# A change to a kernel

A Trainium2 kernel in Tile for eight cores. Each change is traced through the code before it is run; then its result is given, and at the end why.

## The inputs

From the reference program:

~~~python
kernel_name = 'mk_decoder_postln_d1_seqx_r4_80c8ec'
~~~

The reference program's inputs, by name, type and shape, before any split over the cores:

~~~text
x: bfloat16 [2, 512, 1024]
ctx_4096: bfloat16 [2, 1024, 1024]
L0_attn_Wq: bfloat16 [1024, 32, 32]
L0_attn_bq: bfloat16 [32, 32]
L0_attn_Wk: bfloat16 [1024, 32, 8]
L0_attn_bk: bfloat16 [32, 8]
L0_attn_Wv: bfloat16 [1024, 32, 8]
L0_attn_bv: bfloat16 [32, 8]
L0_xattn_x1_scale: bfloat16 [1]
L0_xattn_x1_zp: bfloat16 [1]
L0_xattn_x2_scale: bfloat16 [1]
L0_xattn_x2_zp: bfloat16 [1]
L0_ffn_gate_w: bfloat16 [1024, 8]
L0_ffn_up_w: bfloat16 [1024, 2048]
L0_ffn_down_w: bfloat16 [2048, 1024]
L0_ffn_fc1_w: bfloat16 [1024, 512]
L0_ffn_fc2_w: bfloat16 [512, 1024]
L0_ffn_expert_w: bfloat16 [512, 512]
L0_ffn_ln_gamma: bfloat16 [1024]
L0_ffn_ln_beta: bfloat16 [1024]
~~~

## The kernel

This version passes the check below.

~~~python
import concourse.bass as bass
import concourse.tile as tile
from concourse import mybir
from concourse.libnrt import PhysicalAddress, get_dma_mask_from_physical, logical_to_physical_core_id
from concourse.masks import make_identity
BF = mybir.dt.bfloat16
F32 = mybir.dt.float32
F16 = mybir.dt.float16
ACT = mybir.ActivationFunctionType
ALU = mybir.AluOpType
AX = mybir.AxisListType
EPS = 1e-5
QD = (64, 64, 128)
def input_shard_spec():
    return {
        "x": ("core_a", ("core_b", "hbm"), None),
        "ctx_4096": ("core_a", ("core_b", "hbm"), None),
        "L0_attn_Wq": (("core_b", "hbm"), None, None),
    }
def chip(arm):
    rank = arm.logical % 8
    phys = [logical_to_physical_core_id(arm.logical - rank + r, arm.node_id_4, trn_type="TRN2") for r in range(8)]
    return rank, arm.pa.phys, phys
def send(cc, arm, dst, src, sem, done):
    rank, me, phys = chip(arm)
    mask = get_dma_mask_from_physical(me, me)
    dsts = [bass.Dst(dst, write_sem=sem.sem)]
    for r in (rank ^ 2, rank ^ 3, rank ^ 1):
        pa = PhysicalAddress.from_phys(phys[r])
        assert get_dma_mask_from_physical(me, phys[r]) == mask
        dsts.append(bass.Dst(dst, rid=pa.rid, pnc=pa.pnc, write_sem=sem.sem))
    cc.remote_dma_fused([bass.RemoteDMATransfer(dma_engine_mask=mask, srcs=[src], dsts=dsts)], local_sem=done)
    return bin(mask).count("1")
def kernel(tc: tile.TileContext, ins: dict, outs: list) -> None:
    nc = tc.nc
    pid = nc.partition_id()
    with (
        nc.allow_low_precision("bf16 activations"),
        tc.sbuf_pool(name="w", bufs=1) as wp,
        tc.sbuf_pool(name="p", bufs=2) as pp,
        tc.psum_pool(name="ps", bufs=1) as ps,
    ):
        gath = wp.tile([128, 8, 2, 512], BF, name="gath")
        wqs = [wp.tile([128, 8, n], BF, name="wqs%d" % i) for i, n in enumerate(QD)]
        c16 = [wp.tile([128, 4, 1026], F16, name="c16_%d" % i) for i in range(2)]
        order = (1, 2, 3, 4, 5, 6, 7)
        halves = {1: (7, 8), 2: (0, 1), 3: (2, 3)}
        o_d = outs[0].rearrange("b s n -> (b s) n")
        with tc.collective(replica_groups=[list(range(8))], shared_outs=[gath[:]] + [t[:] for t in wqs + c16], sems=16) as cc:
            with tc.manual_schedule():
                fin = body(tc, nc, cc, ins, wp, pp, ps, wqs, c16)
            for arm in tc.SwitchCoreId([mybir.EngineType.Pool], n=256):
                rank, me, phys = chip(arm)
                cc.wait_inc(cc.sems[9], 16, block_collective=True)
                def put(to, slot, src, sem):
                    pa = PhysicalAddress.from_phys(phys[to])
                    mask = get_dma_mask_from_physical(me, phys[to])
                    cc.remote_dma(slot, src, remote_sem=cc.sems[sem], pid=pa.pnc, routing_id=pa.rid, dma_engine_mask=mask)
                def got(frm, slot, sem):
                    n = bin(get_dma_mask_from_physical(phys[frm], me)).count("1")
                    cc.wait_inc(cc.sems[sem], n, acquire=[slot])
                whole = {4: 4, 5: 5, 6: 15, 7: 6}
                if rank == 0:
                    for r in order:
                        if r in halves:
                            for h in (1, 0):
                                got(r, gath[:, r, h, :], halves[r][1 - h])
                        else:
                            got(5 if r == 7 else r, gath[:, r, :, :], whole[r])
                elif rank in halves:
                    for h in (1, 0):
                        put(0, gath[:, rank, h, :], fin[:, h], halves[rank][1 - h])
                elif rank == 7:
                    put(5, gath[:, 7, :, :], fin, 6)
                else:
                    put(0, gath[:, rank, :, :], fin, whole[rank])
                    if rank == 5:
                        got(7, gath[:, 7, :, :], 6)
                        put(0, gath[:, 7, :, :], gath[:, 7, :, :], 6)
        o_h = o_d.rearrange("t (h n) -> t h n", h=2)
        with tc.If(pid == 0):
            for r, n, h in ((0, 1, 1), (0, 1, 0), (1, 1, 1), (1, 1, 0), (2, 2, 1), (4, 1, None), (2, 2, 0), (5, 1, None), (6, 1, None), (7, 1, None)):
                to = o_h[128 * r:128 * r + 128 * n].rearrange("(r p) h n -> p r h n", p=128)
                src = gath[:, r:r + n] if r else fin.rearrange("p (r h) n -> p r h n", r=1)
                if h is not None:
                    to, src = to[:, :, h, :], src[:, :, h, :]
                nc.sync.dma_start(out=to, in_=src)
def body(tc, nc, cc, ins, wp, pp, ps, wqs, c16):
    pe, dve, act, pool, sp = nc.tensor, nc.vector, nc.scalar, nc.gpsimd, nc.sync
    def W(shape, dt, name):
        return wp.tile(shape, dt, name=name)
    def small(n, name, dt=F32):
        return wp.tile([128, n], dt, name=name)
    def bank(tag, shape=(128, 512), dt=F32, name=None):
        return ps.tile(list(shape), dt, name=name or "ps_" + tag, tag=tag, bufs={"A": 2, "S": 2, "M": 2}.get(tag, 1))
    xs = W([128, 1024], BF, "xs")
    wq = W([128, 2, 1024], BF, "wq")
    wq_mine = [W([128, 2, n], BF, "wq_mine%d" % i) for i, n in enumerate(QD)]
    wk = W([128, 8, 256], BF, "wk")
    wv = W([128, 8, 256], BF, "wv")
    cx = W([128, 2, 1024], BF, "cx")
    cq = W([128, 2, 1026], F16, "cq")
    fc1 = W([128, 8, 512], BF, "fc1")
    gate = W([128, 8, 8], BF, "gate")
    up = W([128, 8, 2048], BF, "up")
    ew = W([128, 4, 512], BF, "ew")
    down = W([128, 16, 1024], BF, "down")
    fc2 = W([128, 4, 1024], BF, "fc2")
    rows = W([128, 1536], BF, "rows")
    sc = W([128, 4], BF, "sc")
    warm = W([128, 128], BF, "warm")
    ident = W([128, 128], BF, "ident")
    make_identity(nc, ident[:])
    dve.memset(warm[:], 0.0)
    row0 = W([128, 128], BF, "row0")
    dve.memset(row0[:], 0.0)
    dve.memset(row0[0:1, :], 1.0)
    dve.memset(rows[:, 0:1536], 0.0)
    ident16 = W([128, 128], F16, "ident16")
    ones32 = W([128, 128], F32, "ones32")
    pool.memset(ones32[:], 1.0)
    eps = W([128, 1], F32, "eps")
    dve.memset(eps[:], EPS)
    dve.tensor_copy(ident16[:], ident[:])
    act.preload_act_table_set("natural_log_exp_and_others")
    for i, n in enumerate(("L0_xattn_x1_scale", "L0_xattn_x1_zp", "L0_xattn_x2_scale", "L0_xattn_x2_zp")):
        (act if i < 2 else pool).dma_start(out=sc[:, i:i + 1], in_=ins[n][:].partition_broadcast(128))
    def row(name, at, n):
        src = ins[name]
        src = src.rearrange("(o d) h -> o (d h)", o=1) if len(src.shape) == 2 else src.rearrange("(o n) -> o n", o=1)
        sp.dma_start(out=rows[0:1, at:at + n], in_=src)
    kt = lambda w: w.rearrange("(k p) n -> p k n", p=128)
    kv = lambda w: w.rearrange("(k p) d g -> p k (d g)", p=128)
    for i in range(2):
        sp.dma_start(out=wq[:, i, :], in_=kv(ins["L0_attn_Wq"])[:, i, :])
    sp.dma_start(out=xs[:], in_=ins["x"][0])
    for i in range(2):
        sp.dma_start(out=wk[:, 4 * i:4 * i + 4, :], in_=kv(ins["L0_attn_Wk"])[:, 4 * i:4 * i + 4, :])
    row("L0_attn_bk", 1024, 256)
    row("L0_attn_bq", 0, 1024)
    junk = bank("A", name="junk")
    for _ in range(20):
        pe.matmul(junk[:, 0:128], lhsT=warm[:], rhs=warm[:], start=True, stop=True)
    wq4 = [wq[:, i, :].rearrange("p (c r) -> p c r", r=4) for i in range(2)]
    wsum = [bank("S", (128, 2, 64), name="wsum"), bank("S", (128, 192), name="wsum")]
    for i in range(2):
        for r in range(4):
            pe.matmul(wsum[0][:, i, :], lhsT=ident[:], rhs=wq4[i][:, 0:64, r], start=(r == 0), stop=(r == 3))
        if i == 0:
            for _ in range(5):
                pe.matmul(junk[:, 0:128], lhsT=warm[:], rhs=warm[:], start=True, stop=True)
    act.copy(wq_mine[0][:], wsum[0][:])
    for r in range(4):
        pe.matmul(wsum[1][:], lhsT=ident[:], rhs=wq4[1][:, 64:256, r], start=(r == 0), stop=(r == 3))
    for i, c in ((1, 0), (2, 64)):
        n = QD[i]
        act.copy(wq_mine[i][:, 1, :], wsum[1][:, c:c + n])
        dve.tensor_reduce(wq_mine[i][:, 0, :], wq4[0][:, 64 + c:64 + c + n, :], axis=AX.X, op=ALU.add)
    for arm in tc.SwitchCoreId([mybir.EngineType.Pool], n=256):
        rank = arm.logical % 8
        for i in range(3):
            slot = wqs[i][:, 2 * (rank % 4):2 * (rank % 4) + 2, :]
            n = send(cc, arm, slot, wq_mine[i][:], cc.sems[12 + i], cc.sems[9])
            cc.wait_inc(cc.sems[9], n, acquire_for_writing=[wq_mine[i][:]])
    for i in range(3):
        cc.wait_inc(cc.sems[12 + i], 64, acquire=[wqs[i][:]])
    def filler(n, tile_):
        for _ in range(n):
            pe.matmul(tile_, lhsT=warm[:], rhs=warm[:], start=True, stop=True)
    def transposed(src, dt, idn, name, evac):
        t = W([128, 8, 128], dt, "t_" + name)
        for h in range(2):
            tp = bank("TV"[h], (128, 4, 128), dt, "tp_" + name)
            for k in range(4):
                pe.transpose(tp[:, k, :], src[:, 512 * h + 128 * k:512 * h + 128 * k + 128], idn[:])
            evac(h, t[:, 4 * h:4 * h + 4, :], tp[:])
        return t
    def copy2(h, o, i):
        if h == 0:
            dve.tensor_copy(o, i)
        else:
            act.copy(o, i)
    xT = transposed(xs, BF, ident, "x", copy2)
    dve.memset(wv[0:1, 0, 0:1], 0.0)
    scf = small(4, "scf")
    dve.tensor_copy(scf[:], sc[:])
    rs = small(4, "rs")
    dve.reciprocal(rs[:], scf[:])
    offs = small(4, "offs")
    dve.tensor_scalar(out=offs[:], in0=scf[:], scalar1=1024.0, scalar2=None, op0=ALU.add)
    noff = small(1, "noff")
    act.activation(noff[:], offs[:, 1:2], ACT.Copy, scale=-1.0)
    noff2 = small(1, "noff2")
    act.activation(noff2[:], offs[:, 3:4], ACT.Copy, scale=-1.0)
    lnrs = small(1, "lnrs")
    act.activation(lnrs[:], rs[:, 0:1], ACT.Ln)
    sp.dma_start(out=wv[:], in_=kv(ins["L0_attn_Wv"]))
    row("L0_attn_bv", 1280, 256)
    sp.dma_start(out=cx[:], in_=kt(ins["ctx_4096"][0]))
    sp.dma_start(out=fc1[:], in_=kt(ins["L0_ffn_fc1_w"]))
    sp.dma_start(out=gate[:], in_=kt(ins["L0_ffn_gate_w"]))
    up_d = kt(ins["L0_ffn_up_w"])
    k_sb = W([128, 32, 8], BF, "k_sb")
    q_sb = W([128, 32, 8], BF, "q_sb")
    v_sb = W([128, 8, 32], BF, "v_sb")
    bq4 = rows[:, 0:1024].rearrange("p (c r) -> p r c", r=4)
    def kv_proj(w, b, tag):
        t = bank(tag, (128, 256), name="kv_ps")
        for k in range(8):
            pe.matmul(t[:], lhsT=xT[:, k, :], rhs=w[:, k, :], start=(k == 0), stop=False)
        pe.matmul(t[:], lhsT=row0[:], rhs=rows[:, b:b + 256], start=False, stop=True)
        return t
    filler(4, junk[:, 0:128])
    t = kv_proj(wk, 1024, "M")
    dve.tensor_copy(k_sb[:].rearrange("p e g -> p (e g)"), t[:])
    q_ps = [bank("A", (128, 64), name="q_ps"), bank("S", (128, 64), name="q_ps"), bank("S", (128, 128), name="q_ps")]
    parts = [slice(0, 64), slice(64, 128), slice(128, 256)]
    for i in range(3):
        for r in range(4):
            pe.matmul(q_ps[i][:], lhsT=row0[:], rhs=bq4[:, r, parts[i]], start=(r == 0), stop=False)
        for k in range(8):
            pe.matmul(q_ps[i][:], lhsT=xT[:, k, :], rhs=wqs[i][:, k, :], start=False, stop=(k == 7))
        act.copy(q_sb[:].rearrange("p d g -> p (d g)")[:, parts[i]], q_ps[i][:])
    y1 = [bank("M", name="y1") for _ in range(2)]
    for h in range(2):
        pe.matmul(y1[h][:], lhsT=ident[:], rhs=xs[:, 512 * h:512 * h + 512], start=True, stop=True)
    DV = GV = 6
    p1s, ss, p2s, avs = {}, {}, {}, {}
    def P1(q, dv=DV):
        p1s[q] = p1 = pp.tile([128, 8, 32, 8], BF, name="p1", tag="p1", bufs=3)
        for eng, lo, hi in ((dve, 0, dv), (pool, dv, 8)):
            n = hi - lo
            eng.tensor_tensor(
                out=p1[:, lo:hi],
                in0=q_sb[:, 8 * q + lo:8 * q + hi, None, :].broadcast_to([128, n, 32, 8]),
                in1=k_sb[:, None, :, :].broadcast_to([128, n, 32, 8]),
                op=ALU.mult,
            )
    def S(q, mid=None):
        ss[q] = s = bank("S", (128, 8, 32), name="s")
        for g in range(8):
            if g == 4 and mid:
                mid()
            pe.matmul(s[:].rearrange("p d e -> p (d e)"), lhsT=ident[:], rhs=p1s[q][:, :, :, g].rearrange("p d e -> p (d e)"), start=(g == 0), stop=(g == 7))
    nms = {}
    def NM(q):
        nms[q] = nm = pp.tile([128, 8], BF, name="nm", tag="nm")
        dve.tensor_reduce(nm[:], ss[q][:], axis=AX.X, op=ALU.max, negate=True)
    def MX(q):
        s = ss[q]
        pe.matmul(s[:], lhsT=ident[:], rhs=nms[q][:, :, None].broadcast_to([128, 8, 32]), start=False, stop=True, skip_group_check=True)
    def EX(q):
        p2s[q] = p2 = pp.tile([128, 9, 8, 32], BF, name="p2", tag="p2", bufs=3)
        act.activation(p2[:, 8], ss[q][:], ACT.Exp, scale=float(1.0 / 32 ** 0.5))
    def P2(q, parts=1):
        p2 = p2s[q]
        w = 32 // parts
        for c in range(parts):
            es = slice(w * c, w * c + w)
            for eng, lo, hi in ((pool, GV, 8), (dve, 0, GV)):
                n = hi - lo
                eng.tensor_tensor(
                    out=p2[:, lo:hi, :, es],
                    in0=p2[:, 8:9, :, es].broadcast_to([128, n, 8, w]),
                    in1=v_sb[:, lo:hi, None, es].broadcast_to([128, n, 8, w]),
                    op=ALU.mult,
                )
    def AV(q, mid=None, at=12):
        avs[q] = av = bank("VT"[q % 2], (128, 8, 9), name="av")
        for e in range(32):
            if e == at and mid:
                mid()
            pe.matmul(av[:], lhsT=ident[:], rhs=p2s[q][:, :, :, e].rearrange("p g d -> p d g"), start=(e == 0), stop=(e == 31))
    ats = {}
    def AT1(q):
        av = avs[q]
        rc = pp.tile([128, 8], F32, name="rc", tag="rc")
        dve.reciprocal(rc[:], av[:, :, 8])
        ats[q] = at = pp.tile([128, 8, 8], BF, name="at", tag="at")
        dve.tensor_tensor(out=at[:], in0=av[:, :, 0:8], in1=rc[:, :, None].broadcast_to([128, 8, 8]), op=ALU.mult)
    def AT2(q):
        at = ats[q]
        h, c = q // 2, 256 * (q % 2)
        pe.matmul(
            y1[h][:, c:c + 256], lhsT=ident[:],
            rhs=at[:].rearrange("p d g -> p (d g)")[:, :, None].broadcast_to([128, 64, 4]),
            start=False, stop=True, skip_group_check=True,
        )
    csum = small(2, "csum")
    def CC(k):
        dve.tensor_scalar(out=cx[:, k, :], in0=cx[:, k, :], scalar1=lo[:], scalar2=hi[:], op0=ALU.max, op1=ALU.min)
    def CA(k):
        act.activation(cq[:, k, 0:1024], cx[:, k, :], ACT.Identity, bias=offs[:, 3:4], scale=rs[:, 2:3], accum_out=csum[:, k:k + 1])
        act.activation(cq[:, k, 1024:1025], csum[:, k:k + 1], ACT.Identity, bias=noff2[:], scale=1.0 / 1024)
    def CS(k, then):
        for arm in tc.SwitchCoreId([mybir.EngineType.Pool], n=256):
            n = send(cc, arm, c16[k][:, arm.logical % 4, :], cq[:, k, :], cc.sems[10 + k], cc.sems[9])
            then()
            if k == 0:
                cc.wait_inc(cc.sems[9], n, acquire_for_writing=[cq[:, k, :]])
        cc.wait_inc(cc.sems[10 + k], 64, acquire=[c16[k][:]])
    st1 = W([128, 3, 6], F32, "st1")
    def mx(q):
        if q not in nms:
            NM(q)
        MX(q)
        EX(q)
    P1(0, 7)
    lo = small(1, "lo")
    dve.scalar_tensor_tensor(out=lo[:], in0=scf[:, 3:4], scalar=-1.0, in1=scf[:, 2:3], op0=ALU.mult, op1=ALU.mult)
    hi = small(1, "hi")
    dve.scalar_tensor_tensor(out=hi[:], in0=scf[:, 2:3], scalar=255.0, in1=lo[:], op0=ALU.mult, op1=ALU.add)
    P1(1)
    S(0)
    P1(2)
    t = kv_proj(wv, 1280, "A")
    act.copy(v_sb[:], t[:].rearrange("p (e g) -> p g e", g=8))
    mx(0)
    CC(0)
    CC(1)
    dve.memset(cq[:, :, 1025:1026], 1.0)
    S(1)
    P2(0)
    CA(0)
    CS(0, lambda: pool.memset(up[0:1, 0, 0:1], 0.0))
    sp.dma_start(out=up[:, :, 0:512], in_=up_d[:, :, 0:512])
    S(2, mid=lambda: mx(1))
    P1(3)
    NM(2)
    AV(0)
    P2(1)
    CA(1)
    mx(2)
    AT1(0)
    S(3)
    CS(1, lambda: pool.memset(up[0:1, 0, 512:513], 0.0))
    for c in range(1, 4):
        sp.dma_start(out=up[:, :, 512 * c:512 * c + 512], in_=up_d[:, :, 512 * c:512 * c + 512])
    gam = W([128, 1024], BF, "gam")
    bet = W([128, 1024], BF, "bet")
    sp.dma_start(out=bet[:], in_=ins["L0_ffn_ln_beta"][:].partition_broadcast(128))
    sp.dma_start(out=gam[:], in_=ins["L0_ffn_ln_gamma"][:].partition_broadcast(128))
    sp.dma_start(out=ew[:], in_=kt(ins["L0_ffn_expert_w"]))
    sp.dma_start(out=fc2[:], in_=kt(ins["L0_ffn_fc2_w"]))
    dn_d = kt(ins["L0_ffn_down_w"])
    for h in range(2):
        for c in range(2):
            sp.dma_start(out=down[:, 8 * c:8 * c + 8, 512 * h:512 * h + 512], in_=dn_d[:, 8 * c:8 * c + 8, 512 * h:512 * h + 512])
    P2(2)
    AV(1, mid=lambda: mx(3), at=26)
    AT2(0)
    AT1(1)
    P2(3)
    s12 = small(1, "s12")
    dve.tensor_tensor(out=s12[:], in0=scf[:, 0:1], in1=scf[:, 2:3], op=ALU.mult)
    s12sq = small(1, "s12sq")
    dve.tensor_tensor(out=s12sq[:], in0=s12[:], in1=s12[:], op=ALU.mult)
    AV(2, mid=lambda: AT2(1), at=20)
    AT1(2)
    dve.bn_stats(st1[:, 0, :], y1[0][:])
    AV(3, mid=lambda: AT2(2), at=26)
    dve.bn_stats(st1[:, 1, :], y1[1][:, 0:256])
    AT1(3)
    AT2(3)
    junk = bank("A", name="junk2")
    filler(36, junk[:, 0:128])
    def ln_rstd(var, bias, name):
        l = small(1, name + "_l")
        act.activation(l[:], var, ACT.Ln, bias=bias)
        r = small(1, name + "_r")
        act.activation(r[:], l[:], ACT.Exp, scale=-0.5)
        return r
    dve.bn_stats(st1[:, 2, :], y1[1][:, 256:512])
    mv1 = small(2, "mv1")
    dve.bn_aggr(mv1[:], st1[:].rearrange("p a b -> p (a b)"))
    l1 = small(1, "l1")
    act.activation(l1[:], mv1[:, 1:2], ACT.Ln, bias=eps[:])
    qa = small(1, "qa")
    act.activation(qa[:], l1[:], ACT.Exp, scale=-0.5, bias=lnrs[:])
    qb = small(1, "qb")
    dve.scalar_tensor_tensor(out=qb[:], in0=mv1[:, 0:1], scalar=qa[:], in1=offs[:, 1:2], op0=ALU.mult, op1=ALU.subtract, reverse1=True)
    q1 = W([128, 1024], F16, "q1")
    def qclamp(cs):
        z = q1[:, cs]
        dve.tensor_scalar(out=z, in0=z, scalar1=1024.0, scalar2=1279.0, op0=ALU.max, op1=ALU.min)
    qt = [slice(256 * c, 256 * c + 256) for c in range(4)]
    q1T = W([128, 8, 128], F16, "q1T")
    qtp = [bank("TV"[h], (128, 4, 128), F16, "tp_q1") for h in range(2)]
    def qtr(c):
        for j in range(2):
            pe.transpose(qtp[c % 2][:, c // 2 * 2 + j, :], q1[:, 256 * c + 128 * j:256 * c + 128 * j + 128], ident16[:])
    q1T4 = q1T[:].rearrange("p (h c j) t -> p h c j t", h=2, c=2)
    for c in (2, 3):
        act.activation(q1[:, qt[c]], y1[1][:, 256 * c - 512:256 * c - 256], ACT.Identity, bias=qb[:], scale=qa[:])
    dve.tensor_scalar(out=q1[:, qt[0]], in0=y1[0][:, 0:256], scalar1=qa[:], scalar2=qb[:], op0=ALU.mult, op1=ALU.add)
    qclamp(qt[0])
    qtr(0)
    qclamp(qt[2])
    qtr(2)
    for h in range(2):
        act.activation(q1T4[:, h, 0], qtp[0][:, 2 * h:2 * h + 2, :], ACT.Identity, bias=noff[:])
    dve.tensor_scalar(out=q1[:, qt[1]], in0=y1[0][:, 256:512], scalar1=qa[:], scalar2=qb[:], op0=ALU.mult, op1=ALU.add)
    qclamp(qt[1])
    qtr(1)
    qclamp(qt[3])
    qtr(3)
    dve.tensor_scalar(out=q1T4[:, :, 1], in0=qtp[1][:].rearrange("p (h j) t -> p h j t", h=2), scalar1=offs[:, 1:2], scalar2=None, op0=ALU.subtract)
    xa = small(1, "xa")
    dve.tensor_tensor(out=xa[:], in0=qa[:], in1=rs[:, 2:3], op=ALU.mult)
    xo = small(1, "xo")
    dve.tensor_scalar(out=xo[:], in0=mv1[:, 0:1], scalar1=xa[:], scalar2=-1.0, op0=ALU.mult, op1=ALU.mult)
    x1n = W([128, 1024], BF, "x1n")
    act.activation(x1n[:, 0:512], y1[0][:], ACT.Identity, bias=xo[:], scale=xa[:])
    dve.tensor_scalar(out=x1n[:, 512:1024], in0=y1[1][:], scalar1=xa[:], scalar2=xo[:], op0=ALU.mult, op1=ALU.add)
    o = [bank("S", name="o0"), bank("S", (128, 256), name="o1"), bank("A", (128, 256), name="o2")]
    ocols = [slice(0, 512), slice(512, 768), slice(768, 1024)]
    x2 = wk[:, 0:4, :].rearrange("p a b -> p (a b)")
    x2T = W([128, 8, 128], BF, "x2T")
    def xmm(i, ks):
        for k in ks:
            pe.matmul(o[i][:], lhsT=q1T[:, k, :], rhs=c16[k % 2][:, k // 2, ocols[i]], start=(k == 0), stop=False)
    def xres(i):
        pe.matmul(o[i][:], lhsT=ident[:], rhs=x1n[:, ocols[i]], start=False, stop=True)
    tps = [bank("V", (128, 4, 128), BF, "tp_x2"), bank("T", (128, 4, 128), BF, "tp_x2")]
    def tpx(ks):
        for k in ks:
            pe.transpose(tps[k // 4][:, k % 4, :], x2[:, 128 * k:128 * k + 128], ident[:])
    def tevac(eng, a, b):
        t = tps[a // 4][:, a % 4:a % 4 + b - a, :]
        (act.copy if eng is act else dve.tensor_copy)(x2T[:, a:b, :], t)
    om = bank("M", (128, 2), name="om")
    xmm(0, (0, 1, 4, 5, 2, 3, 6, 7))
    for k in range(8):
        pe.matmul(om[:], lhsT=q1T[:, k, :], rhs=c16[k % 2][:, k // 2, 1024:1026], start=(k == 0), stop=(k == 7))
    xres(0)
    oms = small(2, "oms")
    dve.tensor_scalar(out=oms[:], in0=om[:], scalar1=s12[:], scalar2=-1.0, op0=ALU.mult, op1=ALU.mult)
    nm2 = small(1, "nm2")
    dve.scalar_tensor_tensor(out=nm2[:], in0=oms[:, 1:2], scalar=offs[:, 3:4], in1=oms[:, 0:1], op0=ALU.mult, op1=ALU.add)
    st2 = W([128, 3, 6], F32, "st2")
    lat = bank("A", (128, 4, 128), name="lat")
    def fc1_mm(ks):
        for m in range(4):
            for k in ks:
                pe.matmul(
                    lat[:, m, :], lhsT=fc1[:, k, 128 * m:128 * m + 128], rhs=x2T[:, k, :],
                    start=(m == 0 and k == 0), stop=(k == 7), skip_group_check=True,
                )
    act.activation(x2[:, ocols[0]], o[0][:], ACT.Identity, bias=nm2[:], scale=s12[:])
    xmm(1, range(8))
    xres(1)
    act.activation(x2[:, ocols[1]], o[1][:], ACT.Identity, bias=nm2[:], scale=s12[:])
    xmm(2, range(4))
    tpx(range(4))
    tevac(dve, 0, 4)
    xmm(2, range(4, 8))
    xres(2)
    dve.tensor_scalar(out=x2[:, ocols[2]], in0=o[2][:], scalar1=s12[:], scalar2=nm2[:], op0=ALU.mult, op1=ALU.add)
    tpx((4, 5))
    tevac(act, 4, 6)
    fc1_mm(range(4))
    tpx((6, 7))
    tevac(dve, 6, 8)
    fc1_mm((4, 5))
    fc1_mm((6, 7))
    for i in range(3):
        dve.bn_stats(st2[:, i, :], o[i][:])
    mv2 = small(2, "mv2")
    dve.bn_aggr(mv2[:], st2[:].rearrange("p a b -> p (a b)"))
    ve2 = small(1, "ve2")
    dve.tensor_scalar(out=ve2[:], in0=mv2[:, 1:2], scalar1=s12sq[:], scalar2=EPS, op0=ALU.mult, op1=ALU.add)
    eps3 = small(1, "eps3")
    dve.tensor_scalar(out=eps3[:], in0=ve2[:], scalar1=ve2[:], scalar2=EPS, op0=ALU.mult, op1=ALU.mult)
    lg = bank("T", (128, 8), name="lg")
    for k in range(8):
        pe.matmul(lg[:], lhsT=x2T[:, k, :], rhs=gate[:, k, :], start=(k == 0), stop=(k == 7))
    lat_sb = W([128, 4, 128], BF, "lat_sb")
    act.copy(lat_sb[:], lat[:])
    rstd2 = ln_rstd(ve2[:], 0.0, "ln2")
    top = small(8, "top")
    dve.max(top[:], lg[:])
    rw = small(1, "rw")
    dve.tensor_tensor(out=rw[:], in0=top[:, 0:1], in1=top[:, 1:2], op=ALU.add)
    drw = W([128, 128], F32, "drw")
    dve.tensor_scalar(out=drw[:], in0=ident[:], scalar1=rw[:], scalar2=None, op0=ALU.mult)
    hT = W([128, 16, 128], BF, "hT")
    rT = W([128, 16, 128], BF, "rT")
    def up_chunk(c):
        hp = bank("S", (128, 4, 128), name="hp")
        for j in range(4):
            m = 4 * c + j
            for k in range(8):
                pe.matmul(hp[:, j, :], lhsT=up[:, k, 128 * m:128 * m + 128], rhs=x2T[:, k, :], start=(k == 0), stop=(k == 7))
        act.activation(rT[:, 4 * c:4 * c + 4, :], hp[:], ACT.Relu)
        dve.tensor_tensor(out=hT[:, 4 * c:4 * c + 4, :], in0=rT[:, 4 * c:4 * c + 4, :], in1=rT[:, 4 * c:4 * c + 4, :], op=ALU.mult)
    up_chunk(0)
    rwb = bank("A", (128, 128), name="rwb")
    pe.matmul(rwb[:], lhsT=ones32[:], rhs=drw[:], start=True, stop=True)
    rwb_sb = W([128, 128], F32, "rwb_sb")
    act.copy(rwb_sb[:], rwb[:])
    xb = wk[:, 4:8, :].rearrange("p a b -> p (a b)")
    act.activation(xb, x2, ACT.Copy, scale=rstd2[:])
    up_chunk(1)
    pool.tensor_tensor(out=xb, in0=xb, in1=bet[:], op=ALU.add)
    up_chunk(2)
    eo = bank("V", (128, 4, 128), name="eo")
    for m in range(4):
        for k in range(4):
            pe.matmul(eo[:, m, :], lhsT=ew[:, k, 128 * m:128 * m + 128], rhs=lat_sb[:, k, :], start=(k == 0), stop=(k == 3))
    eT = W([128, 4, 128], BF, "eT")
    dve.tensor_tensor(out=eT[:], in0=eo[:], in1=rwb_sb[:, None, :].broadcast_to([128, 4, 128]), op=ALU.mult)
    up_chunk(3)
    nident = W([128, 128], BF, "nident")
    dve.tensor_scalar(out=nident[:], in0=ident[:], scalar1=-1.0, scalar2=None, op0=ALU.mult)
    fg = wv[:, 0:4, :].rearrange("p a b -> p (a b)")
    djunk = xT[:].rearrange("p a b -> p (a b)")
    ajunk = xs
    cols = [slice(0, 512), slice(512, 768), slice(768, 896), slice(896, 1024)]
    last, head = cols[3], slice(0, 896)
    N = 1024.0
    def dots(out, a, b, scale, init=0.0, junk=None):
        dve.tensor_tensor_reduce(out=junk, in0=a, in1=b, scale=scale, scalar=init, op0=ALU.mult, op1=ALU.add, accum_out=out)
    stx = W([128, 2, 6], F32, "stx")
    for h in range(2):
        dve.bn_stats(stx[:, h, :], xb[:, 512 * h:512 * h + 512])
    mvx = small(2, "mvx")
    dve.bn_aggr(mvx[:], stx[:].rearrange("p a b -> p (a b)"))
    vxe = small(1, "vxe")
    dve.tensor_scalar(out=vxe[:], in0=mvx[:, 1:2], scalar1=EPS, scalar2=None, op0=ALU.add)
    xc = x2
    dve.tensor_scalar(out=xc, in0=xb, scalar1=mvx[:, 0:1], scalar2=None, op0=ALU.subtract)
    su = W([128, 3, 3], F32, "su")
    uu = small(3, "uu")
    sg = small(2, "sg")
    gg = small(1, "gg")
    act.activation(ajunk[:, head], gam[:, head], ACT.Copy, scale=-1.0, accum_out=sg[:, 0:1])
    act.activation(ajunk[:, head], gam[:, head], ACT.Square, scale=1 / 32.0, accum_out=gg[:])
    dots(sg[:, 1:2], xc[:, head], gam[:, head], -2 / N, junk=djunk[:, head])
    f = [bank("M", name="f0"), bank("M", (128, 256), name="f1"), bank("A", (128, 128), name="f2"), bank("T", (128, 128), name="f3")]
    st3 = W([128, 4, 6], F32, "st3")
    for i in range(4):
        c = cols[i]
        for m in range(16):
            pe.matmul(f[i][:], lhsT=hT[:, m, :], rhs=down[:, m, c], start=(m == 0), stop=False)
        for k in range(4):
            pe.matmul(f[i][:], lhsT=eT[:, k, :], rhs=fc2[:, k, c], start=False, stop=(k == 3))
        if i < 3:
            before = lambda j: su[:, i - 1, j:j + 1] if i else 0.0
            dots(su[:, i, 0:1], f[i][:], gam[:, c], 1.0, before(0), fg[:, c])
            dve.bn_stats(st3[:, i, :], f[i][:])
            act.activation(ajunk[:, c], fg[:, c], ACT.Square, scale=1 / 32.0, accum_out=uu[:, i:i + 1])
            dots(su[:, i, 1:2], fg[:, c], xc[:, c], 2 / N, before(1), djunk[:, c])
            n = c.stop - c.start
            at = (c.start + 512) % 1024
            dots(su[:, i, 2:3], fg[:, c], gam[:, c], -2 / N, before(2), djunk[:, at:at + n])
    uu3 = small(1, "uu3")
    dve.tensor_reduce(uu3[:], uu[:], axis=AX.X, op=ALU.add)
    dve.bn_stats(st3[:, 3, :], f[3][:])
    mv3 = small(2, "mv3")
    dve.bn_aggr(mv3[:], st3[:].rearrange("p a b -> p (a b)"))
    m3 = mv3[:, 0:1]
    ycols = [slice(512, 896), last, slice(0, 384), slice(384, 512)]
    y3 = [bank(b, (128, c.stop - c.start), name="y3") for b, c in zip("SVSM", ycols)]
    for i in (0, 2, 3):
        pe.matmul(y3[i][:], lhsT=ident[:], rhs=fg[:, ycols[i]], start=True, stop=False)
    l3 = small(1, "l3")
    act.activation(l3[:], mv3[:, 1:2], ACT.Ln, bias=eps3[:])
    dm = W([128, 128], BF, "dm")
    pool.tensor_scalar(out=dm[:], in0=ident[:], scalar1=m3, scalar2=-1.0, op0=ALU.mult, op1=ALU.mult)
    for i in (0, 2, 3):
        pe.matmul(y3[i][:], lhsT=dm[:], rhs=gam[:, ycols[i]], start=False, stop=False)
    se = small(1, "se")
    dve.scalar_tensor_tensor(out=fg[:, last], in0=f[3][:], scalar=m3, in1=gam[:, last], op0=ALU.subtract, op1=ALU.mult, accum_out=se[:])
    s3 = W([128, 1], BF, "s3")
    act.activation(s3[:], l3[:], ACT.Exp, scale=0.5)
    ee1 = small(1, "ee1")
    act.activation(ajunk[:, last], fg[:, last], ACT.Square, scale=1 / 32.0, accum_out=ee1[:])
    n = small(2, "n")
    dve.scalar_tensor_tensor(out=n[:], in0=sg[:], scalar=m3, in1=su[:, 2, 0:2], op0=ALU.mult, op1=ALU.add)
    t = small(1, "t")
    pool.tensor_scalar(out=t[:], in0=gg[:], scalar1=m3, scalar2=su[:, 2, 2:3], op0=ALU.mult, op1=ALU.add)
    ee0 = small(1, "ee0")
    pool.tensor_scalar(out=ee0[:], in0=t[:], scalar1=m3, scalar2=uu3[:], op0=ALU.mult, op1=ALU.add)
    pe.matmul(y3[1][:], lhsT=ident[:], rhs=fg[:, last], start=True, stop=False)
    m4 = small(1, "m4")
    dve.tensor_scalar(out=m4[:], in0=n[:, 0:1], scalar1=se[:], scalar2=1 / N, op0=ALU.add, op1=ALU.mult)
    xi = small(1, "xi")
    dve.scalar_tensor_tensor(out=xi[:], in0=s3[:], scalar=vxe[:], in1=n[:, 1:2], op0=ALU.mult, op1=ALU.add)
    dr = W([128, 128], BF, "dr")
    dve.tensor_scalar(out=dr[:], in0=ident[:], scalar1=s3[:], scalar2=None, op0=ALU.mult)
    xe = small(1, "xe")
    dots(xe[:], fg[:, last], xc[:, last], 2 / N, xi[:], djunk[:, 0:128])
    for i in range(4):
        pe.matmul(y3[i][:], lhsT=dr[:], rhs=xc[:, ycols[i]], start=False, stop=True)
    ve = small(1, "ve")
    dve.scalar_tensor_tensor(out=ve[:], in0=m4[:], scalar=m4[:], in1=ee0[:], op0=ALU.mult, op1=ALU.subtract, reverse1=True)
    v4 = small(1, "v4")
    dve.scalar_tensor_tensor(out=v4[:], in0=s3[:], scalar=xe[:], in1=ve[:], op0=ALU.mult, op1=ALU.add)
    rstd4 = ln_rstd(v4[:], ee1[:], "ln4")
    nmr4 = small(1, "nmr4")
    dve.tensor_scalar(out=nmr4[:], in0=m4[:], scalar1=rstd4[:], scalar2=-1.0, op0=ALU.mult, op1=ALU.mult)
    fin = W([128, 1024], BF, "fin")
    for i in range(4):
        c = ycols[i]
        if i in (0, 3):
            dve.tensor_scalar(out=fin[:, c], in0=y3[i][:], scalar1=m4[:], scalar2=rstd4[:], op0=ALU.subtract, op1=ALU.mult)
        else:
            act.activation(fin[:, c], y3[i][:], ACT.Identity, bias=nmr4[:], scale=rstd4[:])
    return fin[:].rearrange("p (h n) -> p h n", h=2)
~~~

## The check

Each version is built for the chip and then run in the instruction-level simulator with its race detector on. The run must end, and the outputs must be finite and agree with the reference within bounds. A version can fail by a data race, a semaphore race, a deadlock, NaN or inf, wrong values, a read of memory that it has not written, or a refusal by the build. The simulator fills memory that was never written with NaN and refuses most reads of bytes that still belong to an earlier tile. Tile gives a tile its slot at its first write; tiles of one tag take their slots in the order in which the code first writes them, while other ready work may be reordered; a deadlock over slots is found when the kernel is built.

## Change 1, to the kernel above

~~~diff
--- before.py
+++ after.py
@@ -117,8 +117,8 @@
     dve.memset(row0[0:1, :], 1.0)
     dve.memset(rows[:, 0:1536], 0.0)
     ident16 = W([128, 128], F16, "ident16")
-    ones32 = W([128, 128], F32, "ones32")
-    pool.memset(ones32[:], 1.0)
+    ones = W([128, 128], BF, "ones")
+    pool.memset(ones[:], 1.0)
     eps = W([128, 1], F32, "eps")
     dve.memset(eps[:], EPS)
     dve.tensor_copy(ident16[:], ident[:])
@@ -353,8 +353,10 @@
     P2(3)
     s12 = small(1, "s12")
     dve.tensor_tensor(out=s12[:], in0=scf[:, 0:1], in1=scf[:, 2:3], op=ALU.mult)
-    s12sq = small(1, "s12sq")
-    dve.tensor_tensor(out=s12sq[:], in0=s12[:], in1=s12[:], op=ALU.mult)
+    ns12 = small(1, "ns12")
+    dve.tensor_scalar(out=ns12[:], in0=s12[:], scalar1=-1.0, scalar2=None, op0=ALU.mult)
+    ns12z = small(1, "ns12z")
+    dve.tensor_tensor(out=ns12z[:], in0=ns12[:], in1=offs[:, 3:4], op=ALU.mult)
     AV(2, mid=lambda: AT2(1), at=20)
     AT1(2)
     dve.bn_stats(st1[:, 0, :], y1[0][:])
@@ -405,22 +407,21 @@
     qclamp(qt[3])
     qtr(3)
     dve.tensor_scalar(out=q1T4[:, :, 1], in0=qtp[1][:].rearrange("p (h j) t -> p h j t", h=2), scalar1=offs[:, 1:2], scalar2=None, op0=ALU.subtract)
+    x1n = W([128, 1024], BF, "x1n")
     xa = small(1, "xa")
-    dve.tensor_tensor(out=xa[:], in0=qa[:], in1=rs[:, 2:3], op=ALU.mult)
+    dve.tensor_tensor(out=xa[:], in0=qa[:], in1=scf[:, 0:1], op=ALU.mult)
     xo = small(1, "xo")
     dve.tensor_scalar(out=xo[:], in0=mv1[:, 0:1], scalar1=xa[:], scalar2=-1.0, op0=ALU.mult, op1=ALU.mult)
-    x1n = W([128, 1024], BF, "x1n")
-    act.activation(x1n[:, 0:512], y1[0][:], ACT.Identity, bias=xo[:], scale=xa[:])
-    dve.tensor_scalar(out=x1n[:, 512:1024], in0=y1[1][:], scalar1=xa[:], scalar2=xo[:], op0=ALU.mult, op1=ALU.add)
     o = [bank("S", name="o0"), bank("S", (128, 256), name="o1"), bank("A", (128, 256), name="o2")]
     ocols = [slice(0, 512), slice(512, 768), slice(768, 1024)]
     x2 = wk[:, 0:4, :].rearrange("p a b -> p (a b)")
     x2T = W([128, 8, 128], BF, "x2T")
     def xmm(i, ks):
         for k in ks:
-            pe.matmul(o[i][:], lhsT=q1T[:, k, :], rhs=c16[k % 2][:, k // 2, ocols[i]], start=(k == 0), stop=False)
-    def xres(i):
-        pe.matmul(o[i][:], lhsT=ident[:], rhs=x1n[:, ocols[i]], start=False, stop=True)
+            pe.matmul(o[i][:], lhsT=q1T[:, k, :], rhs=c16[k % 2][:, k // 2, ocols[i]], start=(k == 0), stop=(k == 7))
+    def xout(i):
+        dve.scalar_tensor_tensor(out=x2[:, ocols[i]], in0=o[i][:], scalar=s12[:], in1=x1n[:, ocols[i]], op0=ALU.mult, op1=ALU.add)
+    om = bank("T", (128, 2), name="om")
     tps = [bank("V", (128, 4, 128), BF, "tp_x2"), bank("T", (128, 4, 128), BF, "tp_x2")]
     def tpx(ks):
         for k in ks:
@@ -428,16 +429,18 @@
     def tevac(eng, a, b):
         t = tps[a // 4][:, a % 4:a % 4 + b - a, :]
         (act.copy if eng is act else dve.tensor_copy)(x2T[:, a:b, :], t)
-    om = bank("M", (128, 2), name="om")
-    xmm(0, (0, 1, 4, 5, 2, 3, 6, 7))
+    xmm(0, (0, 1, 4, 5))
     for k in range(8):
         pe.matmul(om[:], lhsT=q1T[:, k, :], rhs=c16[k % 2][:, k // 2, 1024:1026], start=(k == 0), stop=(k == 7))
-    xres(0)
-    oms = small(2, "oms")
-    dve.tensor_scalar(out=oms[:], in0=om[:], scalar1=s12[:], scalar2=-1.0, op0=ALU.mult, op1=ALU.mult)
-    nm2 = small(1, "nm2")
-    dve.scalar_tensor_tensor(out=nm2[:], in0=oms[:, 1:2], scalar=offs[:, 3:4], in1=oms[:, 0:1], op0=ALU.mult, op1=ALU.add)
-    st2 = W([128, 3, 6], F32, "st2")
+    xmm(0, (2, 3, 6, 7))
+    xmm(1, range(8))
+    xp = small(1, "xp")
+    dve.tensor_scalar(out=xp[:], in0=om[:, 0:1], scalar1=ns12[:], scalar2=xo[:], op0=ALU.mult, op1=ALU.add)
+    xq = small(1, "xq")
+    dve.scalar_tensor_tensor(out=xq[:], in0=om[:, 1:2], scalar=ns12z[:], in1=xp[:], op0=ALU.mult, op1=ALU.add)
+    act.activation(x1n[:, 0:512], y1[0][:], ACT.Identity, bias=xq[:], scale=xa[:])
+    dve.tensor_scalar(out=x1n[:, 512:1024], in0=y1[1][:], scalar1=xa[:], scalar2=xq[:], op0=ALU.mult, op1=ALU.add)
+    st2 = W([128, 2, 6], F32, "st2")
     lat = bank("A", (128, 4, 128), name="lat")
     def fc1_mm(ks):
         for m in range(4):
@@ -446,29 +449,25 @@
                     lat[:, m, :], lhsT=fc1[:, k, 128 * m:128 * m + 128], rhs=x2T[:, k, :],
                     start=(m == 0 and k == 0), stop=(k == 7), skip_group_check=True,
                 )
-    act.activation(x2[:, ocols[0]], o[0][:], ACT.Identity, bias=nm2[:], scale=s12[:])
-    xmm(1, range(8))
-    xres(1)
-    act.activation(x2[:, ocols[1]], o[1][:], ACT.Identity, bias=nm2[:], scale=s12[:])
-    xmm(2, range(4))
+    xout(0)
     tpx(range(4))
-    tevac(dve, 0, 4)
-    xmm(2, range(4, 8))
-    xres(2)
-    dve.tensor_scalar(out=x2[:, ocols[2]], in0=o[2][:], scalar1=s12[:], scalar2=nm2[:], op0=ALU.mult, op1=ALU.add)
+    tevac(act, 0, 4)
+    xmm(2, range(8))
+    xout(1)
     tpx((4, 5))
     tevac(act, 4, 6)
     fc1_mm(range(4))
+    xout(2)
     tpx((6, 7))
     tevac(dve, 6, 8)
     fc1_mm((4, 5))
     fc1_mm((6, 7))
-    for i in range(3):
-        dve.bn_stats(st2[:, i, :], o[i][:])
+    for h in range(2):
+        dve.bn_stats(st2[:, h, :], x2[:, 512 * h:512 * h + 512])
     mv2 = small(2, "mv2")
     dve.bn_aggr(mv2[:], st2[:].rearrange("p a b -> p (a b)"))
     ve2 = small(1, "ve2")
-    dve.tensor_scalar(out=ve2[:], in0=mv2[:, 1:2], scalar1=s12sq[:], scalar2=EPS, op0=ALU.mult, op1=ALU.add)
+    dve.tensor_scalar(out=ve2[:], in0=mv2[:, 1:2], scalar1=EPS, scalar2=None, op0=ALU.add)
     eps3 = small(1, "eps3")
     dve.tensor_scalar(out=eps3[:], in0=ve2[:], scalar1=ve2[:], scalar2=EPS, op0=ALU.mult, op1=ALU.mult)
     lg = bank("T", (128, 8), name="lg")
@@ -481,7 +480,7 @@
     dve.max(top[:], lg[:])
     rw = small(1, "rw")
     dve.tensor_tensor(out=rw[:], in0=top[:, 0:1], in1=top[:, 1:2], op=ALU.add)
-    drw = W([128, 128], F32, "drw")
+    drw = W([128, 128], BF, "drw")
     dve.tensor_scalar(out=drw[:], in0=ident[:], scalar1=rw[:], scalar2=None, op0=ALU.mult)
     hT = W([128, 16, 128], BF, "hT")
     rT = W([128, 16, 128], BF, "rT")
@@ -495,7 +494,7 @@
         dve.tensor_tensor(out=hT[:, 4 * c:4 * c + 4, :], in0=rT[:, 4 * c:4 * c + 4, :], in1=rT[:, 4 * c:4 * c + 4, :], op=ALU.mult)
     up_chunk(0)
     rwb = bank("A", (128, 128), name="rwb")
-    pe.matmul(rwb[:], lhsT=ones32[:], rhs=drw[:], start=True, stop=True)
+    pe.matmul(rwb[:], lhsT=ones[:], rhs=drw[:], start=True, stop=True)
     rwb_sb = W([128, 128], F32, "rwb_sb")
     act.copy(rwb_sb[:], rwb[:])
     xb = wk[:, 4:8, :].rearrange("p a b -> p (a b)")
~~~

### Trace

1. Hunks in order.
 - `ones32` F32 becomes `ones` BF, memset on Pool.
 - `s12sq` goes; `ns12` and `ns12z`, [128,1] F32, come in beside `s12`.
 - `xa` multiplies by `scf[:, 0:1]` instead of `rs[:, 2:3]`. The two `x1n` writes move later, and `xmm` now stops at k == 7.
 - `xres` (PE identity add) is replaced by `xout` (DVE). `om` moves from tag M to tag T.
 - Chain 0 is split around the `om` chain, and `xmm(1)` comes earlier. `oms`/`nm2` become `xp`/`xq`.
 - `st2` shrinks to two chunks read from `x2`, and `ve2` loses `s12sq`.
 - `drw` becomes BF, and the `rwb` matmul uses `ones`.
 No semaphore or remote transfer is altered.

2. Algebra of the scale. `lnrs` is ln(1/s1), so `qa` = exp(-0.5·ln(var+eps) + ln(1/s1)) = rstd/s1. The old `xa` was rstd/(s1·s2), and the later `scale=s12[:]` restored it. The new `xa` = qa·s1 = rstd, and `xo` = -mean·rstd. `xout` computes o·s12 + x1n, so the residual enters at unit scale and the product at s1·s2. Both terms agree with the old formula.

3. Algebra of the shift. The old `nm2` = (-s12·om1)·offs3 + (-s12·om0). The new `xp` = om0·(-s12) + xo, and `xq` = om1·`ns12z` + xp, with ns12z = -s12·offs3. So xq = xo + nm2. `x1n` receives `bias=xq` on its first half and `scalar2=xq` on its second, so each column gets the shift once, and `xout` adds no other. The signs match.

4. Is the shift too large for BF16? The old code added `nm2` in fp32 and rounded only the result; now `x1n`, which is BF, carries xq. Columns 1024 and 1025 of c16 give om0 + offs3·om1, about the row mean of o, where the raw c16 values lie near 1024 to 1279. The size depends on the sum of q over 1024 entries. The normalised row sums to zero before rounding, leaving about 0.29·32, near 9, plus what clamping adds. As an illustration, with scales near 0.02 and centred zero points, 9·1150·0.0004 is about 4, and some clamping could raise it to tens. BF16 spacing there is about 0.03 to 0.25. The product term sums 1024 near-unit products, so x2 is of order 32, and its own BF16 rounding is of the same size. With strongly one-sided zero points the error would be much larger. The input generator's values are not printed, so this stays a residual risk rather than a finding.

5. Tag M. The old `om` was the tile after `y1[1]` and could only take the slot of `y1[0]`. Now the last readers of both y1 banks (the `x1n` writes) need xq, which needs om. Would om in M wait for itself? The line `om = bank("T", (128, 2), name="om")` closes this. M then runs kv_ps, y1[0], y1[1], f0, f1, y3. f0 waits for `x1n`, long done, and y3[3] needs an f bank that has been read by its dots and bn_stats.

6. Tag T, one slot. First writes go qtp[1], om, tps[1], lg, f3. om needs the DVE evacuation into `q1T4[:, :, 1]`, which its own operand needs too. tps[1] is first written at `tpx((4, 5))`. On DVE, `xp` and `xq`, the only readers of om, precede `xout(0)` and `xout(1)`, and tpx((4,5)) needs xout(1). The slot is therefore free on time. tps[1] being created after om also keeps the order. No cycle appears.

7. Tags S and A. o0 and o1 take the slots of s(2) and s(3), both read by EX. They are released after `xout(0)` and `xout(1)`, before the hp tiles. A: o2 follows kv_ps and junk2, lat is written next, and rwb needs o2 released by `xout(2)`. PE reaches rwb after `fc1_mm((6, 7))`, whose operands need that xout anyway.

8. Engine queues by hand.
 - PE: xmm0 over k 0,1,4,5; om over 0..7; xmm0 over 2,3,6,7; xmm1; tpx 0..3; xmm2; tpx 4,5; fc1 0..3; tpx 6,7.
 - DVE: xp, xq, x1n second half, xout0, xout1, xout2, tevac(6,8), bn_stats.
 - ACT: x1n first half, tevac(0,4), tevac(4,6).
 tpx 0..3 waits for xout0, which waits for o0 and ACT's x1n, both dependent only on earlier PE work. xout2 waits for xmm2, already queued before tpx 4,5. Every wait points backward.

9. Accumulation flags. In `xmm`, k = 0 starts and k = 7 stops; chain 0 runs 0,1,4,5 then 2,3,6,7, so 7 is last. The om chain interleaves with it, but T and S are separate banks. By the Trainium skill's PSUM page, a first matmul clears bits over its own 2 KiB bank, so o0's partial sum survives.

10. Operands. `xout` has one PSUM input, one SBUF tensor and an F32 [128,1] scalar; `xp` has two F32 pointer scalars; `xq` has one PSUM input. The skill's PSUM page allows VectorE a single PSUM tensor input, and each has one. All start at partition 0. Output `x2` is BF in SBUF over `wk[:, 0:4]`, whose last reader was the first `kv_proj`.

11. Column slices. xout covers 0:512, 512:768, 768:1024. x1n halves 0:512 and 512:1024 are both written earlier in program order. tpx k = 4,5 reads 512..767, after xout1; k = 6,7 reads 768..1023, after xout2.

12. Statistics. `bn_stats` over x2[0:512] and [512:1024] fills both rows of st2, and bn_aggr reads exactly 12 values. x2 is already in real scale, so var + EPS replaces var·s12² + EPS. `xc = x2` overwrites it only later on the same engine.

13. BF16 `drw`. ones·diag(rw) sums one nonzero per column in fp32 PSUM, so rw is rounded once, at most 2^-9 relative. It multiplies into `eT`, itself BF. Both matmul operands are BF. Remaining references to `ones32`, `s12sq`, `oms`, `nm2`, `xres`: none.

14. Weighing. Data flow, slots and algebra are consistent, and SBUF use shrinks. The riskiest access is om, now ahead of the y1 evacuation; its move to tag T closes the cycle. The residual doubt is the BF16 rounding of xq inside `x1n`. The forecast is a pass.

Verdict before the run: it passes the check (chance of passing: 84 in 100).

### Result

The version passed the check.

## Why change 1 passed

A near version deadlocked:

~~~text
concourse.bass_interp.DeadlockException: Deadlock detected!
Tile om_3485 (needed by I-3490, InstMatmult from kernel.py::434) is waiting for a slot of tag 'M' of pool 'ps' (bufs=2); all of that tag's slots are held by y1_1843, y1_1844.
If the tiles on a line above must be live at the same time, raise bufs= for their tag or give some of them another tag.
Core 0, ins I-3491, InstMatmult from kernel.py::434 deadlocked waiting for instruction I-3490, InstMatmult from kernel.py::434 to start in instruction I-3491
Core 0, ins I-3492, InstMatmult from kernel.py::434 deadlocked waiting for instruction I-3491, InstMatmult from kernel.py::434 to start in instruction I-3492
[cut]
~~~

From that version to this one:

~~~diff
--- before.py
+++ after.py
@@ -422,4 +422,5 @@
     def xout(i):
         dve.scalar_tensor_tensor(out=x2[:, ocols[i]], in0=o[i][:], scalar=s12[:], in1=x1n[:, ocols[i]], op0=ALU.mult, op1=ALU.add)
+    om = bank("T", (128, 2), name="om")
     tps = [bank("V", (128, 4, 128), BF, "tp_x2"), bank("T", (128, 4, 128), BF, "tp_x2")]
     def tpx(ks):
@@ -429,5 +430,4 @@
         t = tps[a // 4][:, a % 4:a % 4 + b - a, :]
         (act.copy if eng is act else dve.tensor_copy)(x2T[:, a:b, :], t)
-    om = bank("M", (128, 2), name="om")
     xmm(0, (0, 1, 4, 5))
     for k in range(8):
~~~

The easiest place to break was the bank of `om`. The change makes the last readers of both y1 banks, the two `x1n` writes, use `xq`; `xq` reads `xp`, and both read `om`. If `om` must wait for a y1 bank, it waits for itself.

The near version did that with `om = bank("M", (128, 2), name="om")`. Its message says tag 'M' has bufs=2 and that all its slots are held by y1_1843 and y1_1844, while om_3485 needs one. In the kernel before the change, the same tag M was safe: its `x1n` writes used `xo` and did not depend on `om`, so a y1 bank came free.

This version moves the line to `om = bank("T", (128, 2), name="om")`. Tag T has one slot. Its earlier tile is `qtp[0]`, which ACT reads into `q1T4[:, h, 0]`; the `om` matmuls need that result anyway. The next T tile is `tps[1]`, first written in `tpx((4, 5))`, which needs `xout(1)`; on the DVE queue that comes after `xp` and `xq`, the only readers of `om`. So the wait is never circular. That the line now stands before `tps` decides nothing, since slots go by first writes. The rule is the slot rule: a tile takes its slot at its first write and needs a freed one.

On a chip. No chip run of this version is shown, and a pass in the simulator leaves that open.

The trace in hindsight. The forecast was right. Step 5 decided it: M would make `om` wait for itself, and step 6 followed tag T.

Step 6, "First writes go qtp[1], om", is false. `bank("TV"[h]...)` puts `qtp[0]` in T and `qtp[1]` in V, so making the slot wait for "the DVE evacuation into `q1T4[:, :, 1]`" is wrong too: ACT empties `qtp[0]` into `q1T4[:, h, 0]`. The closing argument survives, since `om` needs both. Its "`tps[1]` being created after om also keeps the order" is false as well: the order of first writes keeps it, not the order of creation.

Step 5, "could only take the slot of `y1[0]`", is also false: either y1 slot would serve, as the message lists both as holders.

Step 4 rested on guessed scales; the pass settles the rounding of `xq` only for the test's inputs.

Step 13, "at most 2^-9 relative", is false: BF16 spacing is 2^-7 of the lower power of two, as step 4's 0.03 near 4 shows, so one rounding can cost up to about 2^-8.

To carry over. When a change makes the last readers of a pool tag's held tiles depend on a new result, check that the PSUM tile computing that result does not need a slot of that same tag, and trace who empties the slot it does take.
